# Signalling of placed rows between the sync queue and the vector engine in the GNN edge phase

A Trainium2 kernel in raw Bass, reviewed for correctness before it was run.

## The reference

~~~python
import numpy as np
import jax
import jax.numpy as jnp
def _softmax(x, axis=-1):
    return jax.nn.softmax(x, axis=axis)
def _gelu(x):
    return jax.nn.gelu(x, approximate=True)
def _silu(x):
    return jax.nn.silu(x)
def _sigmoid(x):
    return jax.nn.sigmoid(x)
def _layernorm(x, axis=-1, eps=1e-05):
    m = jnp.mean(x, axis=axis, keepdims=True)
    v = jnp.var(x, axis=axis, keepdims=True)
    return (x - m) / jnp.sqrt(v + eps)
def _scatter_add(tgt, idx, src, axis=0):
    return tgt.at[idx].add(src)
def _segment_sum(src, seg, n):
    return jax.ops.segment_sum(src, seg, n)
kernel_name = 'mk_gnn_resnorm_d2_gnn_r8_d7928c'
def setup_inputs(seed: int=0):
    np.random.seed(seed)
    _w = jnp.asarray
    def _rec_inputs():
        import jax
        import jax.numpy as jnp
        _gk = jax.random.key(seed)
        x = -0.0004287 + 1 * jax.random.normal(jax.random.fold_in(_gk, 1), (6250, 160), jnp.float32)
        src = jax.random.randint(jax.random.fold_in(_gk, 2), (200000,), 0, 6250, jnp.int32)
        dst = jnp.minimum((6250 * jax.random.uniform(jax.random.fold_in(_gk, 3), (200000,)) ** 2.0).astype(jnp.int32), 49999)
        _o = jnp.argsort(dst, stable=True)
        src = src[_o]
        dst = dst[_o]
        edge_attr_10 = jax.random.uniform(jax.random.fold_in(_gk, 12), (200000, 10), jnp.float32, 0.0, 1)
        edge_attr_4 = 0.000486536 + 0.999406 * jax.random.normal(jax.random.fold_in(_gk, 13), (200000, 4), jnp.float32)
        edge_attr_64 = 0.000127647 + 1.00004 * jax.random.normal(jax.random.fold_in(_gk, 14), (200000, 64), jnp.float32)
        node_vec1 = -0.00786984 + 0.999612 * jax.random.normal(jax.random.fold_in(_gk, 15), (6250, 1), jnp.float32)
        node_vec1_n2 = -0.00786984 + 0.999612 * jax.random.normal(jax.random.fold_in(_gk, 16), (6250, 1), jnp.float32)
        node_vec1_n3 = -0.00786984 + 0.999612 * jax.random.normal(jax.random.fold_in(_gk, 17), (6250, 1), jnp.float32)
        return (x, src, dst, edge_attr_10, edge_attr_4, edge_attr_64, node_vec1, node_vec1_n2, node_vec1_n3)
    x, src, dst, edge_attr_10, edge_attr_4, edge_attr_64, node_vec1, node_vec1_n2, node_vec1_n3 = _rec_inputs()
    def _L0_gnn_setup():
        import jax, jax.numpy as jnp
        import numpy as np
        N = 3125
        E = 50000
        S = 64
        V = 32
        NB = 10
        H = 100
        WN = 192
        MID = 96
        NUM_NEIGHBORS = 16.0
        C_S = float(np.sin(np.pi / 8.0))
        C_X = float(np.cos(np.pi / 8.0))
        SQRT3 = float(np.sqrt(3.0))
        def fctp_scalar_attr(xs, xv, attr, Ws, Wv):
            s = xs * attr @ Ws
            v = jnp.einsum('nuc,uo->noc', xv * attr[:, :, None], Wv)
            return (s, v)
        key = jax.random.key(seed)
        k = jax.random.split(key, 24)
        def w(i, shape):
            return jax.random.normal(k[i], shape, jnp.float32) / np.sqrt(float(shape[0]))
        return {'node_input': jax.random.normal(k[0], (N, S + 3 * V), jnp.float32), 'node_attr': jax.random.normal(k[1], (N, 1), jnp.float32), 'node_crystal_attr': jax.random.normal(k[2], (N, 1), jnp.float32), 'sym_mask': jax.random.normal(k[3], (N, 1), jnp.float32), 'edge_attr': jax.random.normal(k[4], (E, 4), jnp.float32), 'edge_length_embedded': jax.random.uniform(k[5], (E, NB), dtype=jnp.float32), 'edge_src': jax.random.randint(k[6], (E,), 0, N), 'edge_dst': jax.random.randint(k[7], (E,), 0, N), 'Ws_sc_a': w(8, (S, S)), 'Wv_sc_a': w(9, (V, V)), 'Ws_sc_c': w(10, (S, S)), 'Wv_sc_c': w(11, (V, V)), 'Ws_l1_a': w(12, (S, S)), 'Wv_l1_a': w(13, (V, V)), 'Ws_l1_c': w(14, (S, S)), 'Wv_l1_c': w(15, (V, V)), 'W_fc1': w(16, (NB, H)), 'W_fc2': w(17, (H, WN)), 'Ws_l2_a': w(18, (MID, MID)), 'Wv_l2_a': w(19, (MID, MID)), 'Ws_l2_c': w(20, (MID, MID)), 'Wv_l2_c': w(21, (MID, MID)), 'Ws_l3': w(22, (MID, S)), 'Wv_l3': w(23, (MID, V))}
    _L0_gnn_all = _L0_gnn_setup()
    _L0_gnn_in = {k: v for k, v in _L0_gnn_all.items() if k in ('Ws_sc_a', 'Wv_sc_a', 'Ws_sc_c', 'Wv_sc_c', 'Ws_l1_a', 'Wv_l1_a', 'Ws_l1_c', 'Wv_l1_c', 'W_fc1', 'W_fc2', 'Ws_l2_a', 'Wv_l2_a', 'Ws_l2_c', 'Wv_l2_c', 'Ws_l3', 'Wv_l3')}
    del _L0_gnn_all
    def _L1_gnn_setup():
        import jax, jax.numpy as jnp
        import numpy as np
        N, E = (5000, 80000)
        S_IN, V_IN = (64, 32)
        S_MID, V_MID = (96, 128)
        S_OUT, V_OUT = (96, 32)
        R = 64
        FC_HID = 64
        W_NUMEL = 64 + 64 + 32 + 32 + 32
        NUM_NEIGHBORS = 16.0
        def _inv(d):
            return 1.0 / jnp.sqrt(jnp.float32(d))
        def _forward(node_features, node_attr, edge_attr, edge_scalars, lin1_ws, lin1_wv, fc_w1, fc_w2, sc_ws, sc_wv, lin2_ws, lin2_wv, edge_src, edge_dst):
            n = node_features.shape[0]
            s = node_features[:, :S_IN]
            v = node_features[:, S_IN:].reshape(n, V_IN, 3)
            a = node_attr
            sc_s = s @ sc_ws * a * _inv(S_IN)
            sc_v = jnp.einsum('nci,cd->ndi', v, sc_wv) * a[:, :, None] * _inv(V_IN)
            h_s = s @ lin1_ws * a * _inv(S_IN)
            h_v = jnp.einsum('nci,cd->ndi', v, lin1_wv) * a[:, :, None] * _inv(V_IN)
            hid = jax.nn.silu(edge_scalars @ fc_w1 * _inv(R))
            w = hid @ fc_w2 * _inv(FC_HID)
            w1, w2, w3, w4, w5 = jnp.split(w, [64, 128, 160, 192], axis=-1)
            es = h_s[edge_src]
            ev = h_v[edge_src]
            e0 = edge_attr[:, :1]
            e1 = edge_attr[:, 1:4]
            m_s1 = w1 * es * e0
            m_s2 = w4 * jnp.einsum('eci,ei->ec', ev, e1) * _inv(3)
            m_v1 = (w2 * es)[:, :, None] * e1[:, None, :]
            m_v2 = w3[:, :, None] * ev * e0[:, :, None]
            m_v3 = w5[:, :, None] * jnp.cross(ev, e1[:, None, :]) * _inv(2)
            mid_s = jnp.concatenate([m_s1, m_s2], axis=-1)
            mid_v = jnp.concatenate([m_v1, m_v2, m_v3], axis=1)
            inv_nn = 1.0 / jnp.sqrt(jnp.float32(NUM_NEIGHBORS))
            agg_s = jax.ops.segment_sum(mid_s, edge_dst, num_segments=n) * inv_nn
            agg_v = jax.ops.segment_sum(mid_v, edge_dst, num_segments=n) * inv_nn
            o_s = agg_s @ lin2_ws * a * _inv(S_MID)
            o_v = jnp.einsum('nci,cd->ndi', agg_v, lin2_wv) * a[:, :, None] * _inv(V_MID)
            pre_s = sc_s + o_s
            pre_v = sc_v + o_v
            scalars = jax.nn.silu(pre_s[:, :64])
            gates = jax.nn.sigmoid(pre_s[:, 64:96])
            gated = gates[:, :, None] * pre_v
            return jnp.concatenate([scalars, gated.reshape(n, 3 * V_OUT)], axis=-1)
        key = jax.random.key(seed)
        ks = jax.random.split(key, 13)
        return {'node_features': jax.random.normal(ks[0], (N, S_IN + 3 * V_IN), jnp.float32), 'node_attr': jnp.ones((N, 1), jnp.float32), 'edge_src': jax.random.randint(ks[1], (E,), 0, N), 'edge_dst': jax.random.randint(ks[2], (E,), 0, N), 'edge_attr': jax.random.normal(ks[3], (E, 4), jnp.float32), 'edge_scalars': jax.random.normal(ks[4], (E, R), jnp.float32), 'lin1_ws': jax.random.normal(ks[5], (S_IN, S_IN), jnp.float32), 'lin1_wv': jax.random.normal(ks[6], (V_IN, V_IN), jnp.float32), 'fc_w1': jax.random.normal(ks[7], (R, FC_HID), jnp.float32), 'fc_w2': jax.random.normal(ks[8], (FC_HID, W_NUMEL), jnp.float32), 'sc_ws': jax.random.normal(ks[9], (S_IN, S_OUT), jnp.float32), 'sc_wv': jax.random.normal(ks[10], (V_IN, V_OUT), jnp.float32), 'lin2_ws': jax.random.normal(ks[11], (S_MID, S_OUT), jnp.float32), 'lin2_wv': jax.random.normal(ks[12], (V_MID, V_OUT), jnp.float32)}
    _L1_gnn_all = _L1_gnn_setup()
    _L1_gnn_in = {k: v for k, v in _L1_gnn_all.items() if k in ('lin1_ws', 'lin1_wv', 'fc_w1', 'fc_w2', 'sc_ws', 'sc_wv', 'lin2_ws', 'lin2_wv')}
    del _L1_gnn_all
    return {'x': x, 'src': src, 'dst': dst, 'edge_attr_10': edge_attr_10, 'edge_attr_4': edge_attr_4, 'edge_attr_64': edge_attr_64, 'node_vec1': node_vec1, 'node_vec1_n2': node_vec1_n2, 'node_vec1_n3': node_vec1_n3, 'L0_gnn_Ws_sc_a': _L0_gnn_in['Ws_sc_a'], 'L0_gnn_Wv_sc_a': _L0_gnn_in['Wv_sc_a'], 'L0_gnn_Ws_sc_c': _L0_gnn_in['Ws_sc_c'], 'L0_gnn_Wv_sc_c': _L0_gnn_in['Wv_sc_c'], 'L0_gnn_Ws_l1_a': _L0_gnn_in['Ws_l1_a'], 'L0_gnn_Wv_l1_a': _L0_gnn_in['Wv_l1_a'], 'L0_gnn_Ws_l1_c': _L0_gnn_in['Ws_l1_c'], 'L0_gnn_Wv_l1_c': _L0_gnn_in['Wv_l1_c'], 'L0_gnn_W_fc1': _L0_gnn_in['W_fc1'], 'L0_gnn_W_fc2': _L0_gnn_in['W_fc2'], 'L0_gnn_Ws_l2_a': _L0_gnn_in['Ws_l2_a'], 'L0_gnn_Wv_l2_a': _L0_gnn_in['Wv_l2_a'], 'L0_gnn_Ws_l2_c': _L0_gnn_in['Ws_l2_c'], 'L0_gnn_Wv_l2_c': _L0_gnn_in['Wv_l2_c'], 'L0_gnn_Ws_l3': _L0_gnn_in['Ws_l3'], 'L0_gnn_Wv_l3': _L0_gnn_in['Wv_l3'], 'L1_gnn_lin1_ws': _L1_gnn_in['lin1_ws'], 'L1_gnn_lin1_wv': _L1_gnn_in['lin1_wv'], 'L1_gnn_fc_w1': _L1_gnn_in['fc_w1'], 'L1_gnn_fc_w2': _L1_gnn_in['fc_w2'], 'L1_gnn_sc_ws': _L1_gnn_in['sc_ws'], 'L1_gnn_sc_wv': _L1_gnn_in['sc_wv'], 'L1_gnn_lin2_ws': _L1_gnn_in['lin2_ws'], 'L1_gnn_lin2_wv': _L1_gnn_in['lin2_wv']}
def reference(x, src, dst, edge_attr_10, edge_attr_4, edge_attr_64, node_vec1, node_vec1_n2, node_vec1_n3, L0_gnn_Ws_sc_a, L0_gnn_Wv_sc_a, L0_gnn_Ws_sc_c, L0_gnn_Wv_sc_c, L0_gnn_Ws_l1_a, L0_gnn_Wv_l1_a, L0_gnn_Ws_l1_c, L0_gnn_Wv_l1_c, L0_gnn_W_fc1, L0_gnn_W_fc2, L0_gnn_Ws_l2_a, L0_gnn_Wv_l2_a, L0_gnn_Ws_l2_c, L0_gnn_Wv_l2_c, L0_gnn_Ws_l3, L0_gnn_Wv_l3, L1_gnn_lin1_ws, L1_gnn_lin1_wv, L1_gnn_fc_w1, L1_gnn_fc_w2, L1_gnn_sc_ws, L1_gnn_sc_wv, L1_gnn_lin2_ws, L1_gnn_lin2_wv):
    import jax
    import jax.numpy as jnp
    def _L0_gnn_ref(node_input, node_attr, node_crystal_attr, sym_mask, edge_attr, edge_length_embedded, edge_src, edge_dst, Ws_sc_a, Wv_sc_a, Ws_sc_c, Wv_sc_c, Ws_l1_a, Wv_l1_a, Ws_l1_c, Wv_l1_c, W_fc1, W_fc2, Ws_l2_a, Wv_l2_a, Ws_l2_c, Wv_l2_c, Ws_l3, Wv_l3):
        import jax, jax.numpy as jnp
        import numpy as np
        N = 3125
        E = 50000
        S = 64
        V = 32
        NB = 10
        H = 100
        WN = 192
        MID = 96
        NUM_NEIGHBORS = 16.0
        C_S = float(np.sin(np.pi / 8.0))
        C_X = float(np.cos(np.pi / 8.0))
        SQRT3 = float(np.sqrt(3.0))
        def fctp_scalar_attr(xs, xv, attr, Ws, Wv):
            s = xs * attr @ Ws
            v = jnp.einsum('nuc,uo->noc', xv * attr[:, :, None], Wv)
            return (s, v)
        n = node_input.shape[0]
        xs = node_input[:, :S]
        xv = node_input[:, S:].reshape(n, V, 3)
        ssa, sva = fctp_scalar_attr(xs, xv, node_attr, Ws_sc_a, Wv_sc_a)
        ssc, svc = fctp_scalar_attr(xs, xv, node_crystal_attr, Ws_sc_c, Wv_sc_c)
        s_s, s_v = (ssa + ssc, sva + svc)
        l1a_s, l1a_v = fctp_scalar_attr(xs, xv, node_attr, Ws_l1_a, Wv_l1_a)
        l1c_s, l1c_v = fctp_scalar_attr(xs, xv, node_crystal_attr, Ws_l1_c, Wv_l1_c)
        x1s, x1v = (l1a_s + l1c_s, l1a_v + l1c_v)
        weight = jax.nn.silu(edge_length_embedded @ W_fc1) @ W_fc2
        w0 = weight[:, :S]
        w1 = weight[:, S:2 * S]
        w2 = weight[:, 2 * S:2 * S + V]
        w3 = weight[:, 2 * S + V:]
        gs = x1s[edge_src]
        gv = x1v[edge_src]
        e_s = edge_attr[:, :1]
        e_v = edge_attr[:, 1:]
        mid0a = w0 * gs * e_s
        mid0b = w3 * (jnp.einsum('euc,ec->eu', gv, e_v) / SQRT3)
        mid1a = w1[:, :, None] * gs[:, :, None] * e_v[:, None, :]
        mid1b = w2[:, :, None] * gv * e_s[:, :, None]
        edge_feat = jnp.concatenate([mid0a, mid0b, mid1a.reshape(-1, 3 * S), mid1b.reshape(-1, 3 * V)], axis=-1)
        agg = jax.ops.segment_sum(edge_feat, edge_dst, num_segments=n) / np.sqrt(NUM_NEIGHBORS)
        m_s = agg[:, :MID]
        m_v = agg[:, MID:].reshape(n, MID, 3)
        l2a_s, l2a_v = fctp_scalar_attr(m_s, m_v, node_attr, Ws_l2_a, Wv_l2_a)
        l2c_s, l2c_v = fctp_scalar_attr(m_s, m_v, node_crystal_attr, Ws_l2_c, Wv_l2_c)
        m_s, m_v = (l2a_s + l2c_s, l2a_v + l2c_v)
        o_s, o_v = fctp_scalar_attr(m_s, m_v, sym_mask, Ws_l3, Wv_l3)
        out_s = C_S * s_s + C_X * o_s
        out_v = C_S * s_v + C_X * o_v
        return jnp.concatenate([out_s, out_v.reshape(n, 3 * V)], axis=-1)
    def _L1_gnn_ref(node_features, node_attr, edge_src, edge_dst, edge_attr, edge_scalars, lin1_ws, lin1_wv, fc_w1, fc_w2, sc_ws, sc_wv, lin2_ws, lin2_wv):
        import jax, jax.numpy as jnp
        import numpy as np
        N, E = (5000, 80000)
        S_IN, V_IN = (64, 32)
        S_MID, V_MID = (96, 128)
        S_OUT, V_OUT = (96, 32)
        R = 64
        FC_HID = 64
        W_NUMEL = 64 + 64 + 32 + 32 + 32
        NUM_NEIGHBORS = 16.0
        def _inv(d):
            return 1.0 / jnp.sqrt(jnp.float32(d))
        def _forward(node_features, node_attr, edge_attr, edge_scalars, lin1_ws, lin1_wv, fc_w1, fc_w2, sc_ws, sc_wv, lin2_ws, lin2_wv, edge_src, edge_dst):
            n = node_features.shape[0]
            s = node_features[:, :S_IN]
            v = node_features[:, S_IN:].reshape(n, V_IN, 3)
            a = node_attr
            sc_s = s @ sc_ws * a * _inv(S_IN)
            sc_v = jnp.einsum('nci,cd->ndi', v, sc_wv) * a[:, :, None] * _inv(V_IN)
            h_s = s @ lin1_ws * a * _inv(S_IN)
            h_v = jnp.einsum('nci,cd->ndi', v, lin1_wv) * a[:, :, None] * _inv(V_IN)
            hid = jax.nn.silu(edge_scalars @ fc_w1 * _inv(R))
            w = hid @ fc_w2 * _inv(FC_HID)
            w1, w2, w3, w4, w5 = jnp.split(w, [64, 128, 160, 192], axis=-1)
            es = h_s[edge_src]
            ev = h_v[edge_src]
            e0 = edge_attr[:, :1]
            e1 = edge_attr[:, 1:4]
            m_s1 = w1 * es * e0
            m_s2 = w4 * jnp.einsum('eci,ei->ec', ev, e1) * _inv(3)
            m_v1 = (w2 * es)[:, :, None] * e1[:, None, :]
            m_v2 = w3[:, :, None] * ev * e0[:, :, None]
            m_v3 = w5[:, :, None] * jnp.cross(ev, e1[:, None, :]) * _inv(2)
            mid_s = jnp.concatenate([m_s1, m_s2], axis=-1)
            mid_v = jnp.concatenate([m_v1, m_v2, m_v3], axis=1)
            inv_nn = 1.0 / jnp.sqrt(jnp.float32(NUM_NEIGHBORS))
            agg_s = jax.ops.segment_sum(mid_s, edge_dst, num_segments=n) * inv_nn
            agg_v = jax.ops.segment_sum(mid_v, edge_dst, num_segments=n) * inv_nn
            o_s = agg_s @ lin2_ws * a * _inv(S_MID)
            o_v = jnp.einsum('nci,cd->ndi', agg_v, lin2_wv) * a[:, :, None] * _inv(V_MID)
            pre_s = sc_s + o_s
            pre_v = sc_v + o_v
            scalars = jax.nn.silu(pre_s[:, :64])
            gates = jax.nn.sigmoid(pre_s[:, 64:96])
            gated = gates[:, :, None] * pre_v
            return jnp.concatenate([scalars, gated.reshape(n, 3 * V_OUT)], axis=-1)
        return _forward(node_features, node_attr, edge_attr, edge_scalars, lin1_ws, lin1_wv, fc_w1, fc_w2, sc_ws, sc_wv, lin2_ws, lin2_wv, edge_src, edge_dst)
    x = _layernorm(x + _L0_gnn_ref(x, node_vec1, node_vec1_n2, node_vec1_n3, edge_attr_4, edge_attr_10, src, dst, L0_gnn_Ws_sc_a, L0_gnn_Wv_sc_a, L0_gnn_Ws_sc_c, L0_gnn_Wv_sc_c, L0_gnn_Ws_l1_a, L0_gnn_Wv_l1_a, L0_gnn_Ws_l1_c, L0_gnn_Wv_l1_c, L0_gnn_W_fc1, L0_gnn_W_fc2, L0_gnn_Ws_l2_a, L0_gnn_Wv_l2_a, L0_gnn_Ws_l2_c, L0_gnn_Wv_l2_c, L0_gnn_Ws_l3, L0_gnn_Wv_l3), axis=-1)
    x = _layernorm(x + _L1_gnn_ref(x, node_vec1, src, dst, edge_attr_4, edge_attr_64, L1_gnn_lin1_ws, L1_gnn_lin1_wv, L1_gnn_fc_w1, L1_gnn_fc_w2, L1_gnn_sc_ws, L1_gnn_sc_wv, L1_gnn_lin2_ws, L1_gnn_lin2_wv), axis=-1)
    return x
_drawn_inputs = setup_inputs
def setup_inputs(seed=0):
    import zlib
    import numpy as np
    out = dict(_drawn_inputs(seed))
    spreads = {}
    factors = {}
    for name, (base, spread) in spreads.items():
        noise = np.random.default_rng([zlib.crc32(name.encode()), seed]).standard_normal(out[name].shape)
        drawn = base * np.exp(spread * noise) if base else spread * noise
        out[name] = jnp.asarray(drawn.astype(out[name].dtype))
    for name, factor in factors.items():
        out[name] = (out[name] * factor).astype(out[name].dtype)
    return out
~~~

## The kernel before

This version failed with a semaphore race:

~~~text
SemaphoreRace: SP (I-1984) increments semaphore 148:e0_placed from 96 to 112 and is not ordered after DVE (I-8107)'s wait for it >= 96, which can be met by SP (I-1789) (incremented it to 96) and also by this update: on hardware the wait may pass after either.
~~~

Parts that the change does not touch are left out, as marked.

~~~python
from contextlib import ExitStack
import numpy as np
import concourse.bass as bass
from concourse import mybir
F32 = mybir.dt.float32
I32 = mybir.dt.int32
ALU = mybir.AluOpType
ACT = mybir.ActivationFunctionType
P = 128
NODES, EDGES = 6250, 200000
S, V = 64, 32
V3 = 3 * V
D = V3 + S
NB0, H0 = 10, 100
NB1, H1 = 64, 64
MID = 96
S1 = 96
TPU, UPB = 5, 2
NBODY = 5
NT = TPU * UPB * NBODY
NPAD = NT * P
assert NPAD > NODES and (TPU * UPB) % 2 == 0
TPG = 4
GE = TPG * P
GPB = 4
BODIES = -(-EDGES // (GE * GPB))
G = BODIES * GPB
EPAD = G * GE
T = G * TPG
WIN = 40
assert WIN == 40 and all(((n >> 3) * 205) >> 10 == n // WIN for n in range(NPAD))
SUMW = NPAD + WIN
GQ = 4
GP = G // GQ
assert GP * GQ == G and GP <= P
TAB = 4
EXTRA_BITS = 8
assert NPAD // WIN - 1 < 1 << EXTRA_BITS
WPITCH = 256
WARM_UP = 5
HALF = NT // 2
GAP, ROW = 82, 164
MEAN, VAR = 80, 81
AHEAD = 2
HALF_BODY = 2 * TPG
STEP = GPB * TPG
INDEX_BUFFERS = 2
EMPTY = (2, 1, 1, 1)
assert 0 <= EPAD - EDGES - sum(EMPTY) * P <= (TPG - EMPTY[0]) * P
assert BODIES % 2 == 0 and NT % 2 == 0 and INDEX_BUFFERS == 2
GATHERED = 16 * TPG
FIRST, SPAN = 2, 8
SPANS = (BODIES - FIRST) // SPAN
BATCH = 8
PER_BODY = 4
FETCHED, FETCHED_GROUP = (3, 7), 1
PER_TILE = P // BATCH
assert FIRST + SPAN * SPANS == BODIES and (NT - FIRST) % SPAN == 0 and SPAN == 2 * FETCHED[0] + 2
assert PER_BODY * SPAN == 2 * PER_TILE
def fetched_tile(span, which):
    return ((FIRST + span * SPAN + FETCHED[which]) * GPB + FETCHED_GROUP) * TPG + TPG - 1
C_S, C_X = float(np.sin(np.pi / 8)), float(np.cos(np.pi / 8))
INV_NN = 0.25
EPS = 1e-5
R3, R2 = 1 / float(np.sqrt(3)), 1 / float(np.sqrt(2))
class Layer:
    def __init__(self, index):
        self.index = index
        self.wn = 192 if index == 0 else 256
        self.used = 320 if index == 0 else 512
        self.act_scales = 3 if index == 0 else 4
        self.tiles_per_product = 1 if index == 0 else 2
        self.kin = NB0 if index == 0 else 2 * NB1
        self.hid = H0 if index == 0 else 2 * H1
        self.group_cols = GE // self.tiles_per_product
        self.silu_scale = 1.0 if index == 0 else 1 / float(np.sqrt(NB1))
def kept_tensors(nc, ctx):
    w = {}
# ... lines 79 to 84 left out
    ):
        w[name] = ctx.enter_context(nc.sbuf_tensor("k_" + name, shape, dt))
    w["row_index"] = [ctx.enter_context(nc.sbuf_tensor(f"k_row_index{a}", [PER_TILE, BATCH], I32)) for a in range(2)]
    w["index"] = [ctx.enter_context(nc.sbuf_tensor(f"k_index{k}", [P, STEP], I32)) for k in range(INDEX_BUFFERS)]
# ... lines 89 to 91 left out
def halves(row):
    return row.rearrange("p (h n) -> p h n", n=MEAN)
def at_least(engine, sem, value):
    if not (isinstance(value, int) and value <= 0):
        engine.wait_ge(sem, value)
def setup_phase(nc, d, w, sums):
    with ExitStack() as ctx:
        def sb(name, shape, dt=F32):
            return ctx.enter_context(nc.sbuf_tensor(name, shape, dt))
        def sem(name):
            return ctx.enter_context(nc.semaphore(name))
        CHUNKS = (0, 2, 6, 14, 22, 30, 40, NT)
        STORES = (0, 10, 20, 30, 40, 46, NT)
        PIECES, BY_ACT = 8, 1
        RING = 40
        BANKS, IDENTITIES = 5, 10
# ... lines 108 to 121 left out
        ps_out = ctx.enter_context(nc.psum_tensor("ps_out", [P, 512], F32))
        ps_before = ctx.enter_context(nc.psum_tensor("ps_before", [P, 512], F32))
        ps_centre = ctx.enter_context(nc.psum_tensor("ps_centre", [P, 512], F32))
        ps_node = [ctx.enter_context(nc.psum_tensor(f"s_psn{b}", [P, 512], F32)) for b in range(BANKS)]
# ... lines 126 to 139 left out
        SCALES = (
# ... lines 141 to 146 left out
        CENTRED_SCALES = (("node_s1", 0, 160, 1 / 8), ("node_v1", 0, V3, 1 / float(np.sqrt(V))),
                          ("node_v1", V3, 2 * V3, 0.5 / float(np.sqrt(V))))
        OTHERS = ("fc1_0", "fc2_0", "fc1_1", "fc2_1", "node_s1", "node_v1", "out1")
# ... lines 150 to 152 left out
        def _(sp):
# ... lines 154 to 156 left out
            def store(c):
# ... lines 158 to 160 left out
                for odd in range(2):
                    first, last = tile_of(a + odd), tile_of(b - 2 + odd) + 1
                    sp.dma_start(d["table0"][first * P:last * P, :].rearrange("(k p) n -> p k n", p=P),
                                 h0[:, at + odd:at + b - a:2, :]).then_inc(h_out if c else first_out, 16)
            load(0)
            sp.dma_start(w["node_v0"][:, :], d["node_v0"]).then_inc(node_in, 16)
# ... lines 167 to 252 left out
        def _(pe):
# ... lines 254 to 257 left out
            def project(k):
                if k in CHUNKS:
                    pe.wait_ge(padded, CHUNKS.index(k) + 1)
                    pe.wait_ge(x_in[CHUNKS.index(k)], 32)
                at_least(pe, h_ready, k - BANKS + 1)
                out = ps_node[k % BANKS][:, 0:2 * D].rearrange("p (a n) -> p a n", a=2)
                nc.tensor.matmul(out[:, :, S:D], x_v[:, k * P:(k + 1) * P], w["node_v0"][:, 0:192], start=True, stop=True)
# ... lines 265 to 328 left out
                                               in1=entries[:, :, 1], op0=ALU.mult, op1=ALU.add)
                dve.wait_ge(grp, 6)
                nc.vector.tensor_reduce(total[:, :], extra_f[:, :], mybir.AxisListType.X, ALU.add).then_inc(totalled, 1)
                nc.vector.memset(part_sum[:, 0:1], 0.0).then_inc(grp, 1)
                nc.vector.memset(entries[:, :, 3], 0)
            def partial(q):
                dve.wait_ge(grp, 7 + q)
                nc.vector.tensor_tensor(part_sum[:, q + 1:q + 2], part_sum[:, q:q + 1], extra_f[:, q:q + 1], ALU.add).then_inc(grp, 1)
            def table_entries():
                dve.wait_ge(grp, 10)
                dve.wait_ge(counted, 1)
                nc.vector.tensor_tensor(entries[:, :, 2], part_sum[:, :], ps_before[0:GP, 0:1].broadcast_to([GP, GQ]),
                                        ALU.add).then_inc(grp, 1)
            def add_centre():
                dve.wait_ge(centre_mm, 1)
                nc.vector.tensor_tensor(w["node_v1"][:, :], w["node_v1"][:, :], ps_centre[:, 0:192], ALU.add).then_inc(centred, 1)
                nc.vector.tensor_tensor(w["node_s1"][:, :], w["node_s1"][:, :], ps_centre[:, 192:352], ALU.add).then_inc(centred, 1)
            def relative():
                dve.wait_ge(lo_in, 16)
                dve.wait_ge(dtile_in, 16)
                nc.vector.scalar_tensor_tensor(
                    out=w["dst_rel"][:, 0:T].rearrange("p (g t) -> p g t", t=TPG),
                    in0=dst_tile[:, :].rearrange("p (g t) -> p g t", t=TPG), scalar=float(NPAD - 1),
                    in1=lo_all[:, :].unsqueeze(2).broadcast_to([P, G, TPG]), op0=ALU.min, op1=ALU.subtract).then_inc(rel_made, 1)
            for c in range(len(CHUNKS) - 1):
                nc.vector.memset(x_v[V3:P, CHUNKS[c] * P:CHUNKS[c + 1] * P], 0.0).then_inc(padded, 1)
            dve.wait_ge(attr_in, 16)
            for k in range(NT):
                add_c(k)
                if k == 8:
                    small()
                if k in (24, 25, 26, 27):
                    lowest(k - 24)
                if k in (28, 29, 30, 31):
                    highest(k - 28)
                if k == 29:
                    lowest_kept()
                if k == 32:
                    spans()
                if k == 33:
                    extras()
                if k == 34:
                    totals()
                if k in (35, 36, 37):
                    partial(k - 35)
                if k == 39:
                    table_entries()
                if k == 41:
                    relative()
                if k == 44:
                    add_centre()
            for c in range(2):
                nc.vector.tensor_tensor(w["masked"][:, :, c], w["attr"][:, :, c], w["attr"][:, :, 2], ALU.mult)
            dve.wait_ge(iota_made, 1)
            nc.vector.tensor_copy(w["iota"][:, :], iota_i[:, :]).then_inc(rel_made, 1)
            dve.wait_ge(rel_made, 2)
def edge_phase(nc, d, w, sums, nodes, layer):
    L = layer.index
    table_dram = d[f"table{L}"]
    BASE_LOADS = 32 if L == 0 else 16
    with ExitStack() as ctx:
        def sb(name, shape, dt=F32):
            return ctx.enter_context(nc.sbuf_tensor(f"e{L}_{name}", shape, dt))
        def psum(name, shape):
            return ctx.enter_context(nc.psum_tensor(f"e{L}_{name}", shape, F32))
        def sem(name):
            return ctx.enter_context(nc.semaphore(f"e{L}_{name}"))
        index, dst_rel = w["index"], w["dst_rel"]
        attr = [sb(f"attr{q}", [P, HALF_BODY, 6]) for q in range(2)]
        inputs = [sb(f"inputs{q}", [P, 2 * layer.group_cols]) for q in range(2)]
        rows = [sb(f"rows{j}", [P, TPG, D]) for j in range(GPB)]
        msg = [sb(f"msg{b}", [P, TPG, layer.used]) for b in range(2)]
        hidden = [sb(f"hidden{b}", [layer.hid, layer.group_cols]) for b in range(2)]
        match = [sb(f"match{j}", [P, TPG, 5, WIN]) for j in range(GPB)]
        match_x, msg_x = sb("match_x", [P, 5, WIN]), sb("msg_x", [P, layer.used])
        e_kept = [sb(f"e_kept{q}", [P, 2 * TPG, 6]) for q in range(2)]
        ps_w = [psum(f"w{b}", [P, TPG * WPITCH]) for b in range(2)]
        ps_h = psum("h", [P, GE])
        sum_banks = [psum(f"sum{b}", [P, 512]) for b in range(2)]
        ps_sum = [bank[:, 0:4 * WIN].rearrange("p (c n) -> p c n", n=WIN) for bank in sum_banks]
        ps_base = sum_banks[1][:, 4 * WIN:512]
        xb = sb("xb", [P, 2 * P])
        self_t = sb("self_t", [P, V3 + S1]) if L else None
        ps_misc = psum("misc", [P, 512])
        iota = ps_misc[:, 0:WIN]
        e_p = ps_misc[:, 64:112].rearrange("p (t c) -> p t c", c=6)
        kept_rows = [sb(f"kept_rows{a}", [P, D]) for a in range(2)]
        row_index = w["row_index"]
        prepared, zeroed, cleared = sem("prepared"), sem("zeroed"), sem("cleared")
        row_index_in, row_in = ([sem(f"{name}{a}") for a in range(2)] for name in ("row_index_in", "row_in"))
        placed = sem("placed")
        index_in = [sem(f"index_in{k}") for k in range(INDEX_BUFFERS)]
        attr_in = [sem(f"attr_in{q}") for q in range(2)]
        inputs_in = [sem(f"inputs_in{q}") for q in range(2)]
        gathered = [sem(f"gathered{j}") for j in range(GPB)]
        msg_done = [sem(f"msg_done{j}") for j in range(GPB)]
        hid_done, silu_done, w_done = sem("hid_done"), sem("silu_done"), sem("w_done")
        e_copied, scaled = sem("e_copied"), sem("scaled")
        matched = sem("matched")
        sum_done, added = sem("sum_done"), sem("added")
        x_rel, x_tile, x_matched, x_sum_done, x_added = (sem(n) for n in ("x_rel", "x_tile", "x_matched", "x_sum_done", "x_added"))
        base_in, base_part, self_ready, self_out = (
            sem(n) for n in ("base_in", "base_part", "self_ready", "self_out"))
        block = ctx.enter_context(nc.Block())
        def input_cols(i, q):
            cols = 2 * layer.group_cols
            return d[f"inputs{L}"][:, bass.ds((2 * i + q) * cols, cols)]
        def attr_cols(i, q):
            return d["edge_attr"][:, bass.ds((2 * i + q) * HALF_BODY, HALF_BODY), :]
        @block.sync
        def _(sp):
            def load_index(i, parity):
                landed = [GATHERED * i - 16 * EMPTY[j] for j in range(GPB)]
                if not isinstance(i, int):
                    for value in landed:
                        sp.compute_val(value)
                    sp.wait_ge(prepared, 1)
                for j in range(GPB):
                    sp.wait_ge(gathered[j], landed[j])
                sp.dma_start(index[1 - parity][:, :], d["src"][:, bass.ds((i + 1) * STEP, STEP)]).then_inc(index_in[1 - parity], 32)
            def load_base(i):
                if not (isinstance(i, int) and i == 0):
                    sp.wait_ge(sum_done, GPB * i - GPB + 2)
                rows_of = bass.ds(i * P, P)
                if L == 0:
                    sp.dma_start(nodes[:, bass.ds(i, 1), :], d["x"][rows_of, :].rearrange("(k p) n -> p k n", p=P)).then_inc(base_in, 16)
                    sp.dma_start(xb[:, :], d["xT"][rows_of, :]).then_inc(base_in, 16)
                else:
                    sp.dma_start(xb[:, :], d["yT"][rows_of, :]).then_inc(base_in, 16)
            def store_self(i):
                sp.wait_ge(self_ready, i + 1)
                sp.dma_start(d["self1"][bass.ds(i * P, P), :], self_t[:, :]).then_inc(self_out, 16)
            def load_row_index(which, span):
                sp.dma_start(row_index[which][:, :], d["row_index"][:, which, bass.ds(span * BATCH, BATCH)]).then_inc(row_index_in[which], 16)
            def fetch_rows(which, batch):
                _, numbers = nc.values_load_multi_w_load_instructions(
                    row_index[which][batch:batch + 1, :], engines=[sp.engine], min_val=0, max_val=NPAD - 1,
                    skip_runtime_bounds_check_because="sources are node numbers")
                for r in range(BATCH):
                    p = batch * BATCH + r
                    sp.dma_start(kept_rows[which][p:p + 1, :], table_dram[bass.ds(numbers[r], 1), :]).then_inc(row_in[which], 16)
            def await_row_index(which, span):
                landed = 16 * (span + 1)
                if not isinstance(span, int):
                    sp.compute_val(landed)
                    sp.wait_ge(prepared, 1)
                sp.wait_ge(row_index_in[which], landed)
            def place_rows(span, which):
                landed, summed = 16 * P * (span + 1), GPB * (FIRST + SPAN * span + FETCHED[which] - 1) + FETCHED_GROUP + 1
                sp.compute_val(landed)
                sp.compute_val(summed)
                sp.wait_ge(prepared, 1)
                sp.wait_ge(row_in[which], landed)
                sp.wait_ge(sum_done, summed)
                sp.dma_start(rows[FETCHED_GROUP][:, TPG - 1, :], kept_rows[which][:, :]).then_inc(placed, 16)
            def fetching_body(span, position, with_base):
                i = FIRST + SPAN * span + position
                which, turn = ((position + 1) // PER_BODY) % 2, (position + 1) % PER_BODY
                fetched_for = span + 1 if position == SPAN - 1 else span
                if position not in FETCHED:
                    sp.sem_inc(placed, 16)
                load_index(i, position % 2)
                if turn == 0:
                    await_row_index(which, fetched_for)
                fetch_rows(which, PER_BODY * turn)
                if position in FETCHED:
                    place_rows(span, FETCHED.index(position))
                if with_base:
                    load_base(i)
                if with_base and L == 1:
                    store_self(i - 1)
                for k in range(1, PER_BODY):
                    fetch_rows(which, PER_BODY * turn + k)
                if turn == PER_BODY - 1:
                    load_row_index(which, fetched_for + 1)
            def spans(first, last, with_base):
                with sp.Fori(first, last) as span:
                    for position in range(SPAN):
                        fetching_body(span, position, with_base)
            if L == 0:
                sp.wait_ge(zeroed, 2)
            for q in range(2):
                sp.dma_start(inputs[q][0:layer.kin, :], input_cols(0, q)).then_inc(inputs_in[q], 16)
                sp.dma_start(attr[q][:, :, :], attr_cols(0, q)).then_inc(attr_in[q], 16)
            load_base(0)
            for which in range(2):
                load_row_index(which, 0)
            sp.sem_inc(placed, 16)
            sp.sem_inc(placed, 16)
            load_index(1, 1)
            load_base(1)
            if L == 1:
                store_self(0)
            await_row_index(0, 0)
            for k in range(PER_BODY):
                fetch_rows(0, k)
            spans(0, SPANS // 2, True)
            if L == 1:
                store_self(NT - 1)
            spans(SPANS // 2, SPANS, False)
            for which in range(2):
                sp.wait_ge(row_index_in[which], 16 * (SPANS + 1))
            sp.wait_ge(row_in[0], 16 * (P * SPANS + PER_BODY * BATCH))
            for k in range(2):
                sp.wait_ge(index_in[k], 16 * BODIES)
            if L == 1:
                sp.wait_ge(self_out, 16 * NT)
        @block.gpsimd
        def _(pool):
            def gather(i, position, j):
                k = position % 2
                started = not isinstance(i, int)
                if started:
                    count, summed = 16 * (i - position % 2), GPB * i + j - GPB + 1
                    pool.compute_val(count)
                    pool.compute_val(summed)
                    pool.wait_ge(prepared, 1)
                    pool.wait_ge(index_in[k], count)
                    pool.wait_ge(sum_done, summed)
                elif i:
                    pool.wait_ge(sum_done, GPB * i + j - GPB + 1)
                fetched = started and position in FETCHED and j == FETCHED_GROUP
                tiles = range(0 if started or i else EMPTY[j], TPG - 1 if fetched else TPG)
                for t in tiles:
                    c = j * TPG + t
                    pool.indirect_dma_start(
                        out=rows[j][:, t, :], out_offset=None, in_=table_dram,
                        in_offset=bass.IndirectOffsetOnAxis(ap=index[k][:, c:c + 1], axis=0),
                    ).then_inc(gathered[j], 32 if fetched and t == tiles[-1] else 16)
            for i in range(FIRST):
                for j in range(GPB):
                    gather(i, i, j)
            with pool.Fori(0, SPANS) as span:
                for position in range(SPAN):
                    for j in range(GPB):
                        gather(FIRST + SPAN * span + position, position, j)
        @block.scalar
        def _(act):
            def scale_matches(i, j):
                g, q, e0 = GPB * i + j, j // 2, (j % 2) * TPG
                act.wait_ge(hid_done, g + 1)
                at_least(act, w_done, g - 1)
                nc.scalar.activation(hidden[j % 2][:, :], ps_h[0:layer.hid, 0:layer.group_cols], ACT.Silu,
                                     scale=layer.silu_scale).then_inc(silu_done, 1)
                if j % 2 == 1:
                    act.dma_start(inputs[q][0:layer.kin, :], input_cols(i + 1, q)).then_inc(inputs_in[q], 16)
                if j % 2 == 0:
                    act.wait_ge(attr_in[q], 16 * i + 16)
                act.wait_ge(matched, g + 1)
                for t in range(TPG):
                    for c, e in enumerate((1, 2, 3, 0)[:layer.act_scales]):
                        last = nc.scalar.activation(match[j][:, t, c, :], match[j][:, t, 4, :], ACT.Copy,
                                                    scale=attr[q][:, e0 + t, e:e + 1])
                    if t == 0 and j % 2 == 0 and not (isinstance(g, int) and g == 0):
                        done = GPB * i + j
                        act.wait_ge(scaled, done)
                        act.wait_ge(e_copied, 2 * i + q)
                        act.dma_start(attr[1 - q][:, :, :], attr_cols(i + q, 1 - q)).then_inc(attr_in[1 - q], 16)
                last.then_inc(scaled, 1)
            for j in range(GPB):
                scale_matches(0, j)
            with act.Fori(1, BODIES) as i:
                for j in range(GPB):
                    scale_matches(i, j)
            for q in range(2):
                act.wait_ge(inputs_in[q], 16 * (BODIES + 1))
                act.wait_ge(attr_in[q], 16 * (BODIES + 1 - q))
        @block.tensor
        def _(pe):
            def hid(i, j):
                if j % 2 == 0:
                    pe.wait_ge(inputs_in[j // 2], 16 * i + 16)
                at_least(pe, silu_done, GPB * i + j)
                n = layer.group_cols
                nc.tensor.matmul(ps_h[0:layer.hid, 0:n], w[f"fc1_{L}"][:, :], inputs[j // 2][:, (j % 2) * n:(j % 2) * n + n],
                                 start=True, stop=True).then_inc(hid_done, 1)
            def edge_weights(i, o):
                j = o % GPB
                pe.wait_ge(silu_done, GPB * i + o + 1)
                used, body = (o - 2) % GPB, i + (o - 2) // GPB
                if not (isinstance(body, int) and body < 0):
                    pe.wait_ge(msg_done[used], 16 * body + 16)
                fc2, n = w[f"fc2_{L}"], layer.wn
                for u in range(TPG // layer.tiles_per_product):
                    for h in range(layer.tiles_per_product):
                        c0, k = (u + 2 * h) * WPITCH, fc2.shape[0] // layer.tiles_per_product
                        last = nc.tensor.matmul(ps_w[j % 2][:, c0:c0 + n], hidden[j % 2][k * h:k * h + k, u * P:(u + 1) * P],
                                                fc2[k * h:k * h + k, :], start=True, stop=True)
                last.then_inc(w_done, 1)
            def tile_sums(out, m, m5, opens, closes):
                def product(g, c0, f, which, n=1, first=False, end=False):
                    return nc.tensor.matmul(out[32 * g:32 * g + 32, c0:c0 + n, :], m[:, f:f + 32],
                                            m5[:, which:which + n, :], start=first and opens, stop=end and closes)
                product(0, 0, 64, 0, n=3, first=True)
                product(1, 0, 96, 0, n=3, first=True)
                product(2, 0, 128, 3, first=True)
                product(3, 3, 224, 0, first=True)
                if L == 0:
                    product(2, 1, 160, 3)
                    product(3, 3, 256, 1)
                    product(0, 3, 0, 3, end=True)
                    product(1, 3, 32, 3, end=True)
                    product(2, 2, 192, 3, end=True)
                    return product(3, 3, 288, 2, end=True)
                product(2, 1, 160, 3)
                product(3, 0, 352, 2)
                product(0, 3, 0, 3, end=True)
                product(1, 3, 32, 3, end=True)
                product(2, 2, 320, 1)
                product(3, 0, 480, 1)
                product(2, 2, 448, 0)
                product(3, 1, 384, 0)
                product(2, 3, 256, 1)
                product(3, 1, 416, 2)
                product(2, 3, 288, 2, end=True)
                return product(3, 2, 192, 3, end=True)
            def base(i):
                pe.wait_ge(base_in, BASE_LOADS * i + BASE_LOADS)
                if L == 0:
                    both = ps_base[:, 0:2 * D].rearrange("p (a n) -> p a n", a=2)
                    nc.tensor.matmul(both[:, :, 0:V3], xb[:, 0:P], w["node_v0"][:, 192:384], start=True, stop=True)
                    return nc.tensor.matmul(both[:, :, V3:D], xb[:, P:2 * P], w["node_s0"][:, 256:384], start=True, stop=True)
                nc.tensor.matmul(ps_base[:, 0:V3], xb[:, 0:P], w["node_v1"][:, V3:2 * V3], start=True, stop=True)
                return nc.tensor.matmul(ps_base[:, V3:V3 + S1], xb[:, P:2 * P], w["node_s1"][:, S:S + S1], start=True, stop=True)
            def sum_group(i, o, with_base=False):
                g, j = GPB * i + o, o % GPB
                extras = pe.value_load(w["table"][0:1, bass.ds(g, 1), 1:2], min_val=0, max_val=NPAD // WIN - 1)
                pe.wait_ge(msg_done[j], 16 * (i + o // GPB) + 16)
                pe.wait_ge(scaled, g + 1)
                for t in range(TPG):
                    last = tile_sums(ps_sum[j % 2], msg[j % 2][:, t, :], match[j][:, t, :, :], t == 0, t == TPG - 1)
                if with_base:
                    last = base(i)
                last.then_inc(sum_done, 1)
                with pe.If(extras):
                    before = pe.value_load(w["table"][0:1, bass.ds(g, 1), 2:3], min_val=0, max_val=G * (NPAD // WIN))
                    with pe.Fori(0, extras) as x:
                        with pe.Fori(0, TPG) as t:
                            pe.wait_ge(x_matched, TPG * (before + x) + t + 1)
                            tile_sums(ps_sum[j % 2], msg_x, match_x, True, True).then_inc(x_sum_done, 1)
            if L == 0:
                pe.wait_ge(zeroed, 4)
            for j in range(GPB):
                hid(0, j)
                if j >= 1:
                    edge_weights(0, j - 1)
                if j >= 2:
                    sum_group(0, j - 2, j == 3)
            if L == 0:
                pe.wait_ge(silu_done, GPB)
            for c in range(WARM_UP if L == 0 else 0):
                nc.tensor.matmul(ps_h[:, 0:256], w["ident"][:, :], w["fc2_1"][:, :], start=True, stop=True)
            with pe.Fori(1, NT) as i:
# ... lines 682 to 694 left out
        def _(dve):
# ... lines 696 to 698 left out
            if L == 0:
                for b in range(2):
                    nc.vector.memset(ps_sum[b], 0.0).then_inc(zeroed, 1)
            nc.vector.tensor_copy(iota, w["iota"][:, :]).then_inc(prepared, 1)
            dve.wait_ge(prepared, 1)
            iota_t = iota.unsqueeze(1).broadcast_to([P, TPG, WIN])
            def rel_of(g):
# ... lines 706 to 715 left out
            def node_terms(i):
                row = nodes[:, bass.ds(i, 1), :].rearrange("p k n -> p (k n)")
                if L == 0:
# ... lines 719 to 723 left out
                    return
                at_least(dve, self_out, 16 * i)
                nc.vector.tensor_scalar(self_t[:, :], ps_base[:, 0:V3 + S1], w["ars"][:, bass.ds(i, 1)], None, ALU.mult).then_inc(self_ready, 1)
                nc.vector.tensor_scalar(features(row), features(row), nodes[:, bass.ds(i, 1), MEAN], w["rs"][:, bass.ds(i, 1)],
                                        ALU.subtract, ALU.mult)
            def add_group(i, o, window_at, earlier, count, with_base=False):
                g, j = GPB * i + o, o % GPB
                start, extras = window_at
                window = ps_sum[j % 2]
                dve.wait_ge(sum_done, g + 1)
                dve.wait_ge(earlier, count)
                at = sums[:, :, bass.ds(start, WIN)]
# ... lines 736 to 767 left out
            def messages(i, j):
                g, q, e0 = GPB * i + j, j // 2, (j % 2) * TPG
                if j % 2 == 0:
                    dve.wait_ge(attr_in[q], 16 * i + 16)
                    if not (isinstance(i, int) and g == 0):
                        dve.wait_ge(msg_done[(j - 1) % GPB], 16 * (i + (j - 1) // GPB) + 16)
                    if L == 0:
# ... lines 775 to 786 left out
                dve.wait_ge(gathered[j], GATHERED * i + GATHERED - 16 * EMPTY[j])
                if isinstance(i, int):
                    dve.wait_ge(cleared, GPB)
                if j == FETCHED_GROUP:
                    dve.wait_ge(placed, 16 * i + 16)
                dve.wait_ge(w_done, g + 1)
                wt = ps_w[j % 2][:, :].rearrange("p (t n) -> p t n", n=WPITCH)
# ... lines 794 to 798 left out
                nc.vector.tensor_tensor(comps(m[:, :, 128:224]), w_v(128), comps(r[:, :, 64:160]), ALU.mult)
                window_at = None if isinstance(g, int) and g == 0 else window_of(g - 1)
                last = nc.vector.tensor_tensor(comps(m[:, :, 224:320]), w_v(160), comps(r[:, :, 64:160]), ALU.mult)
                if L == 1:
# ... lines 803 to 824 left out
def layer0_nodes_phase(nc, d, w, sums, nodes):
    with ExitStack() as ctx:
        def sb(name, shape):
            return ctx.enter_context(nc.sbuf_tensor(f"m_{name}", shape, F32))
        def psum(name, shape):
            return ctx.enter_context(nc.psum_tensor(f"m_{name}", shape, F32))
        def sem(name):
            return ctx.enter_context(nc.semaphore(f"m_{name}"))
        TRANSPOSE, COPY, NEXT, SCALE = 5, 6, 10, 11
        RING_T, RING_H = 15, 10
        LAST = 45
# ... lines 836 to 850 left out
        def _(pool):
            for n in range(NT):
                pool.wait_ge(agg_mm, n + 1)
                nc.gpsimd.memset(sums[:, :, n * P:(n + 1) * P if n < NT - 1 else SUMW], 0.0)
        @block.sync
        def _(sp):
# ... lines 857 to 879 left out
        def _(act):
            def copy(n):
                act.wait_ge(tr_mm, n + 1)
                if n % TPU == 0 and n >= RING_T:
                    u = n // TPU
                    act.wait_ge(yT_out[u % len(yT_out)], 16 * (u // len(yT_out)))
                at_least(act, next_mm, n - RING_T + 1)
                nc.scalar.activation(yT[:, n % RING_T, :], ps_tr[n % 2][:, 0:2 * P], ACT.Copy).then_inc(tr_copied, 1)
            def scale(n):
# ... lines 889 to 908 left out
        def _(pe):
            def aggregate(n):
                at_least(pe, y_done, n - 2)
                both = ps_agg[n % 3][:, 0:2 * D].rearrange("p (a n) -> p a n", a=2)
                nodes_of = slice(n * P, (n + 1) * P)
# ... lines 914 to 919 left out
            def transpose(n):
                pe.wait_ge(momented, n + 1)
                at_least(pe, tr_copied, n - 1)
                nc.tensor.transpose(ps_tr[n % 2][:, 0:P], nodes[:, n, 0:P], w["ident"][:, :])
                nc.tensor.transpose(ps_tr[n % 2][:, P:2 * P], nodes[:, n, ROW - 2 - P:ROW - 2], w["ident"][:, :]).then_inc(tr_mm, 1)
            def next_layer(n):
                pe.wait_ge(tr_copied, n + 1)
                at_least(pe, h_ready, n - 2)
                out = ps_next[n % 3]
                nc.tensor.matmul(out[:, S:D], yT[:, n % RING_T, 0:P], w["node_v1"][:, 0:V3], start=True, stop=True)
# ... lines 930 to 978 left out
def layer1_nodes_phase(nc, d, w, sums, nodes):
    with ExitStack() as ctx:
        def sb(name, shape):
            return ctx.enter_context(nc.sbuf_tensor(f"f_{name}", shape, F32))
        def sem(name):
            return ctx.enter_context(nc.semaphore(f"f_{name}"))
        O1 = V3 + S1
        RING, BANKS = 6, 8
        BATCHES = (0, 10, 20, 30, 40, 46, NT)
        DEVIATIONS, RECIPROCALS, SHIFTS, NORMS = 5, 6, 7, 8
        CHUNKS = (0, 5, 15, 30, NT)
        STORES = (0, 5, 10, 15, 20, 25, 30, 35, 40, 45, 48, NT)
# ... lines 991 to 997 left out
        ps = [ctx.enter_context(nc.psum_tensor(f"f_ps{b}", [P, 512], F32)) for b in range(BANKS)]
# ... lines 999 to 1016 left out
        def _(pe):
            for n in range(NT):
                at_least(pe, pre_ready, n - BANKS + 1)
                o, of = ps[n % BANKS], slice(n * P, (n + 1) * P)
                nc.tensor.matmul(o[:, 2 * V:2 * V + P], sums[:, 3, of], w["out1"][:, 2 * P:3 * P], start=True, stop=False)
# ... lines 1022 to 1025 left out
        def _(act):
            def gates(n):
                act.wait_ge(pre_ready, n + 1)
                at_least(act, y_done, n - RING + 1)
                nc.scalar.activation(post[n % RING][:, V3:D], pre[n % RING][:, V3:D], ACT.Silu)
                nc.scalar.activation(tanh[n % RING][:, :], pre[n % RING][:, D:O1], ACT.Tanh, scale=0.5).then_inc(acted, 1)
# ... lines 1032 to 1054 left out
        def _(dve):
            def before_gates(n):
                dve.wait_ge(agg_mm, n + 1)
                if n in CHUNKS:
                    dve.wait_ge(self_in[CHUNKS.index(n)], 16)
                at_least(dve, gated, n - RING + 1)
                nc.vector.scalar_tensor_tensor(out=pre[n % RING][:, :], in0=ps[n % BANKS][:, 0:O1], scalar=w["attr"][:, n, 0:1],
                                               in1=self_rows[:, n, :], op0=ALU.mult, op1=ALU.add).then_inc(pre_ready, 1)
# ... lines 1063 to 1103 left out
INPUTS = (
# ... lines 1105 to 1114 left out
SCRATCH = (
# ... lines 1116 to 1118 left out
def build(nc):
    d = {name: nc.dram_tensor("in_" + name, shape, dt, kind="ExternalInput").ap() for name, shape, dt in INPUTS}
    d["out"] = nc.dram_tensor("out", (NPAD, D), F32, kind="ExternalOutput").ap()
    for name, shape, dt in SCRATCH:
        d[name] = nc.dram_tensor("scratch_" + name, shape, dt).ap()
    with ExitStack() as ctx:
        w = kept_tensors(nc, ctx)
        sums = ctx.enter_context(nc.sbuf_tensor("sums", [P, 4, SUMW], F32))
        setup_phase(nc, d, w, sums)
        nodes = ctx.enter_context(nc.sbuf_tensor("nodes", [P, NT, ROW], F32))
# ... lines 1129 to 1226 left out
~~~

## The change

In the edge phase, two bodies out of every eight take one tile of source rows from single-row fetches and copy it into `rows[1]` with a DMA that raises `placed`. The other bodies raise `placed` directly, so the vector engine waits for the same count in every body. The change moves this direct increment into `none_to_place`. Each one now follows the sum of the previous body's group 1, the same point that `place_rows` already waits for.

~~~diff
--- before.py
+++ after.py
@@ -480,20 +480,27 @@
                 sp.wait_ge(prepared, 1)
                 sp.wait_ge(row_in[which], landed)
                 sp.wait_ge(sum_done, summed)
                 sp.dma_start(rows[FETCHED_GROUP][:, TPG - 1, :], kept_rows[which][:, :]).then_inc(placed, 16)
+            def none_to_place(i):
+                summed = GPB * i - GPB + FETCHED_GROUP + 1
+                if not isinstance(i, int):
+                    sp.compute_val(summed)
+                    sp.wait_ge(prepared, 1)
+                at_least(sp, sum_done, summed)
+                sp.sem_inc(placed, 16)
             def fetching_body(span, position, with_base):
                 i = FIRST + SPAN * span + position
                 which, turn = ((position + 1) // PER_BODY) % 2, (position + 1) % PER_BODY
                 fetched_for = span + 1 if position == SPAN - 1 else span
-                if position not in FETCHED:
-                    sp.sem_inc(placed, 16)
                 load_index(i, position % 2)
                 if turn == 0:
                     await_row_index(which, fetched_for)
                 fetch_rows(which, PER_BODY * turn)
                 if position in FETCHED:
                     place_rows(span, FETCHED.index(position))
+                else:
+                    none_to_place(i)
                 if with_base:
                     load_base(i)
                 if with_base and L == 1:
                     store_self(i - 1)
@@ -513,10 +520,10 @@
             load_base(0)
             for which in range(2):
                 load_row_index(which, 0)
             sp.sem_inc(placed, 16)
-            sp.sem_inc(placed, 16)
             load_index(1, 1)
+            none_to_place(1)
             load_base(1)
             if L == 1:
                 store_self(0)
             await_row_index(0, 0)
~~~

## The check

The check is the build for the chip, then a run in the instruction-level simulator with its race detector on. The run must end, and the outputs must be finite and agree with the reference within bounds. The ways it can end:

A. it passes
B. a data race: two accesses to the same memory (SBUF, PSUM or DRAM) that nothing orders, a PSUM bank conflict among them
C. a semaphore race: a wait that different increments can meet, or an increment or clear that is not ordered with a wait and can change what the wait sees
D. deadlock or hang: instructions wait on each other for ever, whether the build finds the cycle, the simulator stops, or the run times out
E. NaN or inf turns up in an output or on the way
F. wrong values: finite, but they differ from the reference by more than the check allows
G. a read of memory that was never written or still holds another tile's data, or an access out of bounds
H. the build refuses the kernel: no space, an operand or instruction that the hardware rules do not allow, or a check of the builder such as low-precision accumulation
I. the chip stops the program with an error

## The review, before the run

**`placed`: increments against waits.** In body i, DVE waits `dve.wait_ge(placed, 16 * i + 16)` before group 1.
- SP raises it once per body by 16. Bodies 0 and 1 do so in the prologue, six bodies of each span through `none_to_place`, and positions 3 and 7 through the DMA in `place_rows`.
- The total is 16·98, which equals the last wait.

**Order of each increment.** The reported race was a DMA increment (80 to 96, body 5) followed by an SP increment (96 to 112, body 6) that did not wait for it. The Trainium skill (DMA: Bandwidth & Descriptors) says each participating engine of a DMA posts its own separate +1 when its data lands, so the later SP increment could release DVE early.

`none_to_place(6)` now waits for `sum_done` ≥ 4·6−4+2 = 22. That count is the sum of g = 21, which is body 5, group 1. The chain is:
- DVE's wait for 96
- `msg_done[1]`
- PE's `pe.wait_ge(msg_done[j], ...)`
- `last.then_inc(sum_done, 1)`
- SP's wait, then `sem_inc`

In the other direction, `place_rows` at body 5 waits for `sum_done` ≥ 4·4+2 = 18, which is after DVE's wait for 80. The wrap from position 7 (body 9) to position 0 (body 10) uses the same formula: 4·10−2 = 38, g = 37, body 9, group 1. Body 1 waits for 2, which is body 0, group 1. Every trip is covered.

**Deadlock.** This is the main new risk, because SP now blocks where it did not before.
- `none_to_place(i)` needs only sum (i−1, 1). That needs the gathers of body i−1, already awaited in `load_index(i)`, and `placed` = 16·i, raised one body earlier.
- It also needs `base(i-1)`, whose loads were issued by `load_base(i-1)` in the previous body.
- `load_index(i)` still precedes it, so Pool has the index for body i+1.
- In bodies with a base, `load_base(i)` already waited for the same value, GPB·i−GPB+2.
- In bodies without a base, `place_rows` already stalls in this way at two positions. Pool's own gather of group 1 waits for the same count.
- In layer 1, `store_self` comes after the increment, so that body's `placed` is not held by it.

**`rows[1][:, 3, :]`.** The place DMA writes it after sum (i−1, 1), so the earlier reader is done. The next gather into it waits for `sum_done` ≥ 4(i+1)−2 = 4i+2. Safe.

**`kept_rows`.** `kept_rows[0]` is placed at position 3 and rewritten from position 7. SP's waits at positions 4 to 6 now carry the completion of that DMA. `kept_rows[1]` goes from position 7 to position 3 of the next span, also ordered.

**`row_in`.** Before the loop 32 rows are fetched for tile 0, and positions 0 to 2 add 96, giving 128 and 16·128 per span. Nothing more is added to `row_in[0]` until position 7, after SP's own wait. The final wait of 16·(128·12+32) matches.

**`row_index_in`.** One initial load plus one per span gives 16·13, equal to `16 * (SPANS + 1)`. The reload at turn 3 follows the register loads on SP.

**`gathered[1]`.** A fetched body raises 16+16+32 = 64, the same as an ordinary one.

**Build.** `none_to_place` uses the same `compute_val` and `prepared` idiom as `place_rows`. Its value equals the one that `load_base` already computes, so the second loop should need no more registers than the first.

**Numerics and layout.** Arithmetic and addresses are untouched.

**Least trust.** The steps after body 6 deserve the least: position 7, the wrap into the next span, the spans without a base, and layer 1. The reported failure stopped the run before them. The counts above close for each, but the host-side row numbers and some DVE lines are not shown.

Chances: A 78%, B 4%, C 7%, D 4%, E 1%, F 3%, G 1%, H 1%, I 1%.

Forecast: A

## The result

The version deadlocked.

~~~text
DeadlockException: Deadlock detected!
simulate(): machine quiescent with 5 timeline(s) still parked — deadlock:
  core 0 I-9519: parked on SemWait { wait: SyncWait { sync_type: semaphore, id: 150, ant_name: Some("e0_index_in1"), wait_mode: sem_ge_imm, wait_value: Some(1568), wait_reg: None }, receive_overhead_ns: 0 }
  core 0 I-9526: parked on SemWait { wait: SyncWait { sync_type: semaphore, id: 97, ant_name: Some("barrier_Pool_Activation_PE_DVE_SP_release"), wait_mode: sem_ge_imm, wait_value: Some(1), wait_reg: None }, receive_overhead_ns: 4 }
  core 0 I-9528: parked on SemWait { wait: SyncWait { sync_type: semaphore, id: 97, ant_name: Some("barrier_Pool_Activation_PE_DVE_SP_release"), wait_mode: sem_ge_imm, wait_value: Some(1), wait_reg: None }, receive_overhead_ns: 12 }
  core 0 I-9530: parked on SemWait { wait: SyncWait { sync_type: semaphore, id: 97, ant_name: Some("barrier_Pool_Activation_PE_DVE_SP_release"), wait_mode: sem_ge_imm, wait_value: Some(1), wait_reg: None }, receive_overhead_ns: 11 }
  core 0 I-9534: parked on SemWait { wait: SyncWait { sync_type: semaphore, id: 96, ant_name: Some("barrier_Pool_Activation_PE_DVE_SP_gather"), wait_mode: sem_ge_imm, wait_value: Some(4), wait_reg: None }, receive_overhead_ns: 8 }
  The program has branches, so an instruction said to be still to come may never run.
  Core 0: SP is stuck at I-9519 (UnconditionalBranch): e0_index_in1 (Sem150) is 1536 and must be >= 1568. Everything found on this core that adds to it has run; SP I-4651 (DMACopy, kernel.py:448) is the last in program order.
  Core 0: DVE is stuck at I-9530 (EventSemaphore, just before kernel.py:972): barrier_Pool_Activation_PE_DVE_SP_release (Sem97) is 0 and must be >= 1. PL I-9535 (EventSemaphore, just before kernel.py:861) would add 4, but comes 1 instruction after I-9534, where PL is stuck; 3 more instructions would add to it.
  Core 0: ACT is stuck at I-9526 (EventSemaphore, just before kernel.py:894): barrier_Pool_Activation_PE_DVE_SP_release (Sem97) is 0 and must be >= 1. PL I-9535 (EventSemaphore, just before kernel.py:861) would add 4, but comes 1 instruction after I-9534, where PL is stuck; 3 more instructions would add to it.
  Core 0: PE is stuck at I-9528 (EventSemaphore, just before kernel.py:921): barrier_Pool_Activation_PE_DVE_SP_release (Sem97) is 0 and must be >= 1. PL I-9535 (EventSemaphore, just before kernel.py:861) would add 4, but comes 1 instruction after I-9534, where PL is stuck; 3 more instructions would add to it.
  ... the rest is left out
~~~

## The repair

A later version passed the same check. Against the failing version:

~~~diff
--- before.py
+++ after.py
@@ -531,19 +531,19 @@
                 fetch_rows(0, k)
             spans(0, SPANS // 2, True)
             if L == 1:
                 store_self(NT - 1)
             spans(SPANS // 2, SPANS, False)
             for which in range(2):
                 sp.wait_ge(row_index_in[which], 16 * (SPANS + 1))
             sp.wait_ge(row_in[0], 16 * (P * SPANS + PER_BODY * BATCH))
             for k in range(2):
-                sp.wait_ge(index_in[k], 16 * BODIES)
+                sp.wait_ge(index_in[k], 16 * BODIES - 32 * k)
             if L == 1:
                 sp.wait_ge(self_out, 16 * NT)
         @block.gpsimd
         def _(pool):
             def gather(i, position, j):
                 k = position % 2
                 started = not isinstance(i, int)
                 if started:
                     count, summed = 16 * (i - position % 2), GPB * i + j - GPB + 1
~~~

## Why

The fault is in the drain at the end of SP's program:

`sp.wait_ge(index_in[k], 16 * BODIES)`, run for `k` 0 and 1.

It asks both semaphores for the same total, but the two receive different totals.

**Counting the increments.** `load_index(i, parity)` ends in `.then_inc(index_in[1 - parity], 32)`, and the parity passed is that of i. An odd i therefore adds 32 to `index_in[0]`, and an even i adds 32 to `index_in[1]`.
- `BODIES` is ⌈200000/2048⌉ = 98, and `SPANS` is 12.
- The prologue calls `load_index(1, 1)` and no `load_index(0, ...)`.
- The two loops call `load_index(i, position % 2)` for i = 2 to 97. Since `FIRST` is 2, the position has the parity of i.
- `index_in[0]`: i = 1, 3, …, 97 is 49 loads, and 49·32 = 1568.
- `index_in[1]`: i = 2, 4, …, 96 is 48 loads, and 48·32 = 1536.

`16 * BODIES` is 1568. The wait for `k` = 0 can be met, and the wait for `k` = 1 is short by one load for ever. These are the tool's numbers: `e0_index_in1 (Sem150) is 1536 and must be >= 1568`, with everything that adds to it already run.

**Order of events.** In SP's code the holder would have to be a `load_index` with even i, and all of those precede the drain. Nothing later on any engine adds to the semaphore, so this is an unreachable count and not a cycle. SP had passed the drains of `row_index_in` and `row_in[0]` and the one of `index_in[0]`.

The other four parked engines are victims. Pool waits for 4 on the barrier's gather semaphore. DVE, ACT and PE wait for the release, which Pool would give one instruction later. The semaphore names and the parked engines show SP as the missing arrival. The four have left layer 0's edge block, so all of its bodies had run.

**Relation to the change.** The change did not create the fault. The drain line is the same in the kernel before, and so are the calls to `load_index`. There the semaphore race ended the run earlier. That the older version would also have stopped here follows from the same count; not run.

**The repair.** `16 * BODIES - 32 * k` gives 1568 for `k` = 0 and 1536 for `k` = 1, the exact totals. SP still waits for every index load to land, so this is a cure and not a weakened check. It agrees with Pool, whose last wait on `index_in[1]` is at i = 97, position 7: 16·(97−1) = 1536.

Every other line of that hunk is context. `none_to_place` and its call sites are unchanged in the version that passed.

**Not settled.** The failing run stopped in layer 0. The same line and the same counts apply in layer 1, so it would have stuck there as well; not run.

## On a chip

It would do harm on a chip: by the code's own counts the semaphore ends at 1536 and SP waits for 1568, so SP would never leave the block. The Trainium skill (Debugging Trainium Hangs) names unsatisfiable semaphore waits as a cause of kernel hangs, which end when the execution times out; no chip run is shown.

## The review in hindsight

The review missed the fault. Its deadlock section opens with "This is the main new risk, because SP now blocks where it did not before" and then examines the new wait in `none_to_place`, what it needs and what it could hold up. Of the index loads themselves it says "`load_index(i)` still precedes it, so Pool has the index for body i+1". That settles the order of the loads and leaves their total uncounted.

It counted the final waits of `row_in` and `row_index_in`, and skipped the drain of `index_in` two lines further on. It then wrote "The counts above close for each", although `index_in` was not among them. That drain, a line the change leaves alone, went unexamined.

Yet it had itself noted that the reported failure stopped the run before the later steps, so nothing after the loops had been reached. The lone `load_index(1, 1)` in the prologue shows the asymmetry: 49 loads for one buffer, 48 for the other, against one common `16 * BODIES`.

The account of `placed` stands. Layer 0's bodies all ran without a race or a stall, and the later version passed with that code unchanged.

## What to carry to other kernels

When an earlier failure stopped the run early, count the waits that lie past that point as new code, even if the change leaves them alone. For two alternating buffers with a semaphore each, total the increments per semaphore, prologue included, and set each total against its own final wait. A prologue that primes only one of the pair can make the totals differ by one load, as here with an even number of loads in the loops; a common drain value equal to the larger total is then unreachable for the other semaphore.
